# A change to a kernel

A Trainium2 kernel in raw Bass. Each change is traced through the code before it is run; then its result is given, and at the end why.

## The inputs

The reference program's inputs, by name, type and shape:

~~~text
x: float32 [256, 512]
src: int32 [4096]
dst: int32 [4096]
edge_weight: float32 [4096]
L0_gnn_weight: float32 [512, 512]
L0_gnn_bias: float32 [512]
L0_mix_Wq: float32 [512, 512]
L0_mix_bq: float32 [512]
L0_mix_Wk: float32 [512, 512]
L0_mix_bk: float32 [512]
L0_mix_Wv: float32 [512, 512]
L0_mix_bv: float32 [512]
L0_mix_Wp: float32 [512, 512]
L0_mix_bp: float32 [512]
L0_ffn_r_w1: float32 [512, 128]
L0_ffn_r_b1: float32 [128]
L0_ffn_r_w2: float32 [128, 3]
L0_ffn_r_b2: float32 [3]
L0_ffn_wq0: float32 [512, 512]
L0_ffn_wk0: float32 [512, 512]
L0_ffn_wv0: float32 [512, 512]
L0_ffn_wo0: float32 [512, 512]
L0_ffn_wq1: float32 [512, 512]
L0_ffn_wk1: float32 [512, 256]
L0_ffn_wv1: float32 [512, 256]
L0_ffn_wo1: float32 [512, 512]
L0_ffn_wq2: float32 [512, 512]
L0_ffn_wk2: float32 [512, 64]
L0_ffn_wv2: float32 [512, 64]
L0_ffn_wo2: float32 [512, 512]
L1_gnn_Wm: float32 [512, 256]
L1_gnn_bm: float32 [256]
L1_gnn_W1: float32 [512, 128]
L1_gnn_b1: float32 [128]
L1_gnn_gamma: float32 [128]
L1_gnn_beta: float32 [128]
L1_gnn_W2: float32 [128, 512]
L1_gnn_b2: float32 [512]
L1_mix_Wq: float32 [512, 512]
L1_mix_Wk: float32 [512, 512]
L1_mix_Wv: float32 [512, 512]
L1_mix_Wo: float32 [512, 512]
L1_mix_omega_q: float32 [64, 64]
L1_mix_omega_k: float32 [64, 64]
L1_ffn_router_w1: float32 [128, 512]
L1_ffn_router_b1: float32 [128]
L1_ffn_router_w2: float32 [8, 128]
L1_ffn_router_b2: float32 [8]
L1_ffn_norm_s_w: float32 [512]
L1_ffn_norm_s_b: float32 [512]
L1_ffn_norm_t_w: float32 [512]
L1_ffn_norm_t_b: float32 [512]
L1_ffn_sp_in_w: float32 [4, 1536, 512]
L1_ffn_sp_in_b: float32 [4, 1536]
L1_ffn_sp_out_w: float32 [4, 512, 512]
L1_ffn_sp_out_b: float32 [4, 512]
L1_ffn_tq_w: float32 [4, 512, 512]
L1_ffn_tq_b: float32 [4, 512]
L1_ffn_tk_w: float32 [4, 512, 512]
L1_ffn_tk_b: float32 [4, 512]
L1_ffn_tv_w: float32 [4, 512, 512]
L1_ffn_tv_b: float32 [4, 512]
L1_ffn_tp_w: float32 [4, 512, 512]
L1_ffn_tp_b: float32 [4, 512]
L1_ffn_cross_in_w: float32 [1536, 512]
L1_ffn_cross_in_b: float32 [1536]
L1_ffn_cross_out_w: float32 [512, 512]
L1_ffn_cross_out_b: float32 [512]
L1_ffn_norm_mlp_w: float32 [512]
L1_ffn_norm_mlp_b: float32 [512]
L1_ffn_mlp_w1: float32 [2048, 512]
L1_ffn_mlp_b1: float32 [2048]
L1_ffn_mlp_w2: float32 [512, 2048]
L1_ffn_mlp_b2: float32 [512]
~~~

## The kernel

This version passes the check below. Parts that the changes do not touch are left out, as marked.

~~~python
from contextlib import ExitStack
import numpy as np
import concourse.bass as bass
from concourse import mybir
ALU = mybir.AluOpType
ACT = mybir.ActivationFunctionType
AX = mybir.AxisListType
F32 = mybir.dt.float32
BF16 = mybir.dt.bfloat16
I32 = mybir.dt.int32
F32R = mybir.dt.float32r
P = 128
N = 256
D = 512
H = 8
NT = N // P
DC = D // P
HP = H // 2
# ... lines 19 to 29 left out
FC = 4 * D // P
# ... lines 31 to 34 left out
RAW = 12
# ... lines 36 to 55 left out
def pair_of(p):
    return [2 * p, 2 * p + 1] if 0 <= p < HP else []
def meanwhile(a, p):
    jobs = MEANWHILE.get(a, [])
    return jobs[0:2] if p == HP else jobs[2:] if p == HP + 1 else []
def both(*names):
    return [f"{n}.{t}" for n in names for t in range(2)]
# ... lines 63 to 83 stand in the diff
SPLIT_SCORES = ["ffn", "sp", "cr"]
LAST_JOB = {w: f"{w}.1" for w in WEIGHTS} | {"graph": "g.out.1"}
LAST_JOB |= {f"up_{i}": f"up.{2 * i + 1}" for i in range(4)} | {f"down_{i}": "down.1" for i in range(4)}
ROW_DONE = {"mix_k": "mix_k.1", "mix_v": "mix_v.1", "gnn": "mix_p.1", "mix_p": "mix_p.1", "graph_in": "g.hid",
            "graph_out": "g.out.1", "sp_v": "sp_v.1", "tm_v": "tm_v.1", "cr_v": "cr_v.1", "cr_o": "cr_o.1",
# ... lines 89 to 91 left out
def ring():
    first, width, holds, n = [], [], [], 0
# ... lines 94 to 104 left out
RING_AT, RING_WIDTH, RING_HOLDS = ring()
def loads_until(n):
    return sum(RING_HOLDS[m] is not None for m in range(n % RAW, n + 1, RAW))
def held_last(n):
    return next((RING_HOLDS[m] for m in range(n - RAW, -1, -RAW) if RING_HOLDS[m] is not None), None)
LOW_ON_VECTOR = [4 * WEIGHTS.index(w) + c for w, cs in (("mix_v", (1, 3)), ("mix_q", (1, 3)), ("ffn_q", (2, 3)),
# ... lines 111 to 117 stand in the diff
    with ExitStack() as ctx:
        def sb(name, shape, dt=F32):
            return ctx.enter_context(nc.sbuf_tensor(name, shape, dt))
        def sem(name):
            return ctx.enter_context(nc.semaphore(name))
# ... lines 123 to 129 left out
        XT = [sb(f"XT{i}", [P, DC, N], F32R) for i in range(2)]
        with ExitStack() as counting:
            hot_odd = counting.enter_context(nc.sbuf_tensor("hot_odd", [P, EG, 4, N], F32R))
        XT2 = [sb(f"XT2{i}", [P, DC, N], F32R) for i in range(2)]
        OT = [sb(f"OT{i}", [P, DC, N], F32R) for i in range(2)]
# ... lines 135 to 137 left out
        V = sb("V", [P, NT, HP, P + 1])
        O = sb("O", [P, NT, D])
        with ExitStack() as early:
            PR = early.enter_context(nc.sbuf_tensor("PR", [P, 4, NT * N], F32))
            PT = early.enter_context(nc.sbuf_tensor("PT", [P, 4, NT * N], F32))
# ... lines 143 to 149 left out
        big2 = sb("big2", [P, 1024])
# ... lines 151 to 154 left out
        ident = sb("ident", [P, P])
# ... lines 156 to 161 left out
        scol = sb("scol", [P, 3 * DC])
# ... lines 163 to 184 left out
        psum_ = sb("psum_", [P, H, NT])
        rprob = sb("rprob", [P, NT, H])
# ... lines 187 to 209 left out
        msg = XT2
        SP, TM = XT, XT2
# ... lines 212 to 215 left out
        banks = [ctx.enter_context(nc.psum_tensor(f"bank{i}", [P, 512], F32)) for i in range(8)]
        acc = banks[6:8]
# ... lines 218 to 222 left out
        split_high = sem("split_high")
        split_low = sem("split_low")
        q_high, q_low, k_high = sem("q_high"), sem("q_low"), sem("k_high")
        row_loaded = [sem(f"row_loaded{i}") for i in range(ROWS)]
        full = [sem(f"bank_full{i}") for i in range(ROTATING)]
        read = [sem(f"bank_read{i}") for i in range(ROTATING)]
        acc_full, acc_read = sem("acc_full"), sem("acc_read")
        x_loaded = [sem(f"x_loaded{t}") for t in range(NT)]
        edges_loaded, params_loaded = sem("edges_loaded"), sem("params_loaded")
        scol_loaded, tcol_loaded = sem("scol_loaded"), sem("tcol_loaded")
        consts = sem("consts")
        gate_max, gate_neg, gate_exp = sem("gate_max"), sem("gate_neg"), sem("gate_exp")
        hots_src, hots_squared, hots_weighted = sem("hots_src"), sem("hots_squared"), sem("hots_weighted")
        weight_parts, hots_copied = sem("weight_parts"), sem("hots_copied")
        hots_plain, hots_scaled = sem("hots_plain"), sem("hots_scaled")
        hots_used, counts_full, sums_full = sem("hots_used"), sem("counts_full"), sem("sums_full")
        dst_ready, sq_ready, row_sum, pool_read = sem("dst_ready"), sem("sq_ready"), sem("row_sum"), sem("pool_read")
        ln_var, ln_rstd, ln_out = sem("ln_var"), sem("ln_rstd"), sem("ln_out")
        biases_added, graph_biased = sem("biases_added"), sem("graph_biased")
# ... lines 242 to 248 stand in the diff
        def bank(job):
            return banks[TURN[job][1]]
        def filled(eng, job):
            eng.wait_ge(full[TURN[job][1]], TURN[job][0] + 1)
        def stored(eng, job):
            eng.wait_ge(read[TURN[job][1]], TURN[job][0] + 1)
        def full_of(job):
            return full[TURN[job][1]]
        def read_of(job):
            return read[TURN[job][1]]
        def quarter(w, c):
            return 4 * WEIGHTS.index(w) + c
        def low_ready(eng, k):
            if k in LOW_ON_VECTOR:
                eng.wait_ge(low_done[1], LOW_ON_VECTOR.index(k) + 1)
            else:
                eng.wait_ge(low_done[0], LOW_ON_POOL.index(k) + 1)
        def raw(k, choice=None):
            at = RING_AT[k] % RAW
# ... lines 268 to 270 left out
        def parts(k):
            i, c = divmod(k, 4)
            return wh[:, i % SPLIT, c, :], wl[:, i % SPLIT, c, :]
        def high_out(eng, job):
            eng.wait_ge(high_taken, HIGH.index(job) + 1)
# ... lines 276 to 288 left out
        def row(name):
            return rslot[:, BIAS_ROWS.index(name) % ROWS, :]
        def column(name, i=0):
            return col[:, COLS[name][0] + i:COLS[name][0] + i + 1]
        def by_pair(ap):
# ... lines 294 to 299 stand in the diff
            for t in range(NT):
                sp.dma_start(X[:, t, :], x[t * P:(t + 1) * P, :]).then_inc(x_loaded[t], 16)
            index = {}
            def load_row(name):
                i = BIAS_ROWS.index(name)
# ... lines 305 to 314 left out
            def load_quarter(w, c, choice=0):
                family, part = (w.split("_") + [""])[:2]
# ... lines 317 to 372 left out
        def _(pe):
            mm, transpose = nc.tensor.matmul, nc.tensor.transpose
            def take(job):
                turn, b = TURN[job]
                if turn:
                    pe.wait_ge(read[b], turn)
                return banks[b]
            def keep_warm(n, ps=acc[0]):
                for _ in range(n):
                    mm(ps[:, 0:P], ident[:, :], ident[:, :], start=True, stop=True)
# ... lines 383 to 391 left out
            def with_low(ps, w, src, t):
                for c in range(DC):
                    last = mm(ps[:, :], src[1][:, c, token(t)], parts(quarter(w, c))[0], start=False, stop=c == DC - 1)
                last.then_inc(full_of(f"{w}.{t}"), 1)
# ... lines 396 to 420 left out
            def per_token(w, src, t, turned=None):
                if turned:
                    high_out(pe, f"{turned}.{t}")
                ps = take(f"{w}.{t}")
                with_high(ps, w, src, t)
                if turned:
                    stored(pe, f"{turned}.{t}")
                with_low(ps, w, src, t)
            LAG = 2
            def both_tiles(w, src):
                pss = [take(f"{w}.{t}") for t in range(NT)]
                for c in range(DC + LAG):
# ... lines 433 to 442 left out
                    high, low = parts(quarter(w, b))
# ... lines 444 to 448 left out
            def routed_halves(w, src, high, low):
                pss = [take(f"{w}.{j}") for j in range(2)]
                def passes(c, w_part, x_part, begin=False, end=False):
                    for j in range(2):
# ... lines 453 to 456 left out
                        if end:
                            last.then_inc(full_of(f"{w}.{j}"), 1)
                high(0)
                for c in range(FETCHED):
                    pe.wait_ge(high_done, quarter(w, c) + 1)
# ... lines 462 to 468 left out
                high(1)
                low(1)
                for c in range(FETCHED, DC):
                    pe.wait_ge(high_done, quarter(w, c) + 1)
                    passes(c, 0, 0)
# ... lines 474 to 486 stand in the diff
                for i in range(2):
                    high(i)
                    for j in range(2):
                        features_with_high(pss[j], w, src, j, (2 * i, 2 * i + 1), i == 0)
                for i in range(2):
                    low(i)
                    if i == 0:
                        for j in range(2):
                            features_with_low(pss[j], w, src, j, (0, 1))
                for j in range(2):
                    features_with_low(pss[j], w, src, j, (2, 3)).then_inc(full_of(jobs[j]), 1)
            def two_chunks(prefix, src, n):
                pss = [take(f"{prefix}.{j}") for j in range(2)]
                for t in range(NT):
                    pe.wait_ge(ln_out, 2 * n + t + 1)
                    for j in range(2):
                        for f in range(2):
                            at = f * N + t * P
# ... lines 505 to 556 left out
            def linear_products(name, qphi, first):
                if name == "per":
                    keep_warm(5)
                pe.wait_ge(phi_ready, first + 4)
# ... lines 561 to 563 left out
                for t in range(NT):
                    for p in range(HP):
                        at = t * H + 2 * p
                        last = mm(ps[:, at:at + 2], qphi[:, p, token(t)], KS[:, p, :], start=True, stop=True)
                last.then_inc(full_of(f"{name}.den"), 1)
                for t in range(NT):
                    ps = take(f"{name}.num.{t}")
                    for p in range(HP):
                        last = mm(ps[:, token(p)], qphi[:, p, token(t)], KV[:, p, :], start=True, stop=True)
                    last.then_inc(full_of(f"{name}.num.{t}"), 1)
# ... lines 574 to 585 stand in the diff
            def router_hidden(n):
                pe.wait_ge(params_loaded, 16 * 7)
                pe.wait_ge(pool_read, 3 + n)
                ps = take(f"r{n}.hid")
                for c in range(DC):
                    last = mm(ps[:, 0:1], router_w[:, n, token(c)], pool_c[:, c:c + 1], start=c == 0, stop=c == DC - 1)
                last.then_inc(full_of(f"r{n}.hid"), 1)
            def router_logits(n):
# ... lines 594 to 596 left out
                mm(ps[0:1, 0:b - a], hid_c[:, :], col[:, a:b], start=True, stop=True)\
                    .then_inc(full_of(f"r{n}.out"), 1)
            def attention(name, behind_first_scores):
                a, causal = ATTENTIONS.index(name), name == "tm"
                def scores(pair):
# ... lines 602 to 608 left out
                    pss = [take(f"{name}.s{h}") for h in pair]
# ... lines 610 to 612 left out
                    if not causal:
                        for t in range(NT):
                            at, last_tile = slice(t * N, (t + 1) * N), t == NT - 1
                            for q, k in ((0, 0), (0, 1), (1, 0)):
                                for i in range(2):
                                    last = mm(pss[i][:, at], halves_of(QR[q], token(t))[i],
                                              halves_of(KR[k], slice(None))[i], start=t == q == k == 0, stop=q == 1,
                                              skip_group_check=True)
                                    if last_tile and q == 1:
                                        last.then_inc(full_of(f"{name}.s{pair[i]}"), 1)
# ... lines 623 to 627 left out
                    for i in range(2):
                        for t in range(NT):
                            last = mm(pss[i][:, t * N + t * P:t * N + (t + 1) * P], ident16[:, :], mask16[:, :],
                                      start=False, stop=True, skip_group_check=True)
                        last.then_inc(full_of(f"{name}.s{pair[i]}"), 1)
# ... lines 633 to 654 stand in the diff
                    if p == 0:
                        behind_first_scores()
                    for job in meanwhile(name, p):
# ... lines 658 to 676 stand in the diff
            transpose(take("gateT")[:, 0:P], gmax[:, 0:1].broadcast_to([P, P]), ident[:, :])\
                .then_inc(full_of("gateT"), 1)
            keep_warm(24)
            to_features("xT0", XN, LN_IN0)
# ... lines 681 to 717 left out
            for t in range(NT):
# ... lines 719 to 721 left out
                last.then_inc(full_of(f"adj.{t}"), 1)
# ... lines 723 to 729 left out
            def turned_whole(i):
                for t in range(NT):
                    stored(pe, f"xT1.{t}")
            routed_halves("ffn_q", XT, lambda i: None, turned_whole)
            for j in range(2):
                per_feature("ffn_k", XT, j)
            pe.wait_ge(att_ready, 1)
# ... lines 737 to 745 stand in the diff
            ps = take("g.feat")
            for t in range(NT):
                high_out(pe, f"xT2.{t}")
                for c in range(DC):
                    for i, part in enumerate(graph_w(c * N, N)):
                        mm(ps[:, t * N:(t + 1) * N], XT[0][:, c, token(t)], part, start=t == c == i == 0, stop=False,
                           skip_group_check=True)
# ... lines 753 to 759 left out
                    turn_tile("xT2", XN, LN_IN1, 1)
# ... lines 761 to 825 left out
            keep_warm(8)
            routed_halves("sp_q", XT, lambda i: pe.wait_ge(split_high, 1 + i), lambda i: pe.wait_ge(split_low, 2 + i))
            for j in range(2):
                per_feature("sp_k", XT, j)
# ... lines 830 to 852 stand in the diff
            fresh_features("up_0", ["up.0", "up.1"], XT, lambda i: pe.wait_ge(split_high, 9 + i),
                           lambda i: stored(pe, f"xT4.{i}"))
            for j in range(2, FC // 2):
                per_feature(f"up_{j // 2}", XT, j, f"up.{j}")
            for t in range(NT):
# ... lines 858 to 865 left out
                last.then_inc(full_of(f"down.{t}"), 1)
        @block.vector
        def _(dve):
            v = nc.vector
            steps = [0]
            def link(ins):
                steps[0] += 1
                ins.then_inc(dve_step, 1)
                dve.wait_ge(dve_step, steps[0])
# ... lines 875 to 903 left out
            def weight_low(w):
                for c in range(DC):
                    k = quarter(w, c)
                    if k in LOW_ON_VECTOR:
                        dve.wait_ge(high_done, k + 1)
                        hi, lo = parts(k)
                        v.tensor_tensor(lo, raw(k), hi.bitcast(F32), ALU.subtract).then_inc(low_done[1], 1)
            def turned_low(prefix, pair, t):
                job = f"{prefix}.{t}"
                high_out(dve, job)
                v.tensor_tensor(pair[1][:, :, token(t)], bank(job)[:, :].rearrange("p (c n) -> p c n", c=DC),
                                pair[0][:, :, token(t)].bitcast(F32), ALU.subtract).then_inc(read_of(job), 1)
# ... lines 916 to 919 left out
            def value_row(t, name):
                job = f"{name}.{t}"
                filled(dve, job)
                v.tensor_tensor(V[:, t, :, 0:P], by_pair(bank(job)[:, :]), by_pair(row_there(name)), ALU.add)\
                    .then_inc(read_of(job), 1)
# ... lines 925 to 943 left out
            def by_head(ap):
                return ap.rearrange("p (h d) -> p h d", h=H)
# ... lines 946 to 962 left out
            def route(n, k, groups):
                w = k * groups
                a, b = (0, K0) if n == 0 else (K0, K0 + 2 * K1)
                lg, pr, hit, at = r[:, 0:w], r[:, 8:8 + w], r[:, 16:16 + w], r[:, 24:24 + groups]
# ... lines 967 to 983 left out
            def spatial_low():
                for j in range(2):
                    job = f"sp_o.{j}"
                    dve.wait_ge(split_high, 5 + j)
                    for f in range(2):
                        c = 2 * j + f
                        last = v.scalar_tensor_tensor(SP[1][:, c, :], bank(job)[:, f * N:(f + 1) * N],
                                                      scol[:, 2 * DC + c:2 * DC + c + 1], SP[0][:, c, :].bitcast(F32),
                                                      ALU.add, ALU.subtract)
                    last.then_inc(read_of(job), 1)
            def attention(name, behind_first_scores):
                a, causal = ATTENTIONS.index(name), name == "tm"
                for p in range(HP + 1):
                    for h in pair_of(p):
                        filled(dve, f"{name}.s{h}")
                        ps = bank(f"{name}.s{h}")
                        if causal:
                            v.tensor_reduce(nmax[:, h, 0:1], ps[:, 0:P], AX.X, ALU.max, negate=True)
                            v.tensor_reduce(nmax[:, h, 1:2], ps[:, N:2 * N], AX.X, ALU.max, negate=True)\
                                .then_inc(score_max, 1)
                        else:
                            v.tensor_reduce(nmax[:, h, :], ps[:, :].rearrange("p (t n) -> p t n", t=NT), AX.X, ALU.max,
                                            negate=True).then_inc(score_max, 1)
                    if p == 0:
                        behind_first_scores()
                    for h in pair_of(p - 1):
# ... lines 1010 to 1023 stand in the diff
                v.tensor_tensor(X[:, t, :], bank(job)[:, :], X[:, t, :], ALU.add).then_inc(read_of(job), 1)
                stored(dve, job)
            def scaled_query(job, j, bias):
# ... lines 1027 to 1030 left out
                last.then_inc(read_of(job), 1)
            def query_low(name, j):
                dve.wait_ge(q_high, 2 * SPLIT_SCORES.index(name) + j + 1)
                v.tensor_tensor(chunks(QR[1], j), chunks(Q, j), chunks(QR[0], j).bitcast(F32), ALU.subtract)\
                    .then_inc(q_low, 1)
            def key_low(name, j, bias):
                job = f"{name}_k.{j}"
                dve.wait_ge(k_high, 2 * SPLIT_SCORES.index(name) + j + 1)
# ... lines 1039 to 1160 left out
            for j in range(2):
                job = f"ffn_q.{j}"
                dve.wait_ge(q_high, j + 1)
                v.scalar_tensor_tensor(chunks(QR[1], j), by_chunk(job), SCALE, chunks(QR[0], j).bitcast(F32), ALU.mult,
                                       ALU.subtract).then_inc(read_of(job), 1)
            for j in range(2):
                job = f"ffn_k.{j}"
                dve.wait_ge(k_high, j + 1)
                v.tensor_tensor(chunks(KR[1], j), by_chunk(job), chunks(KR[0], j).bitcast(F32), ALU.subtract)\
                    .then_inc(read_of(job), 1)
            def ffn_values():
                filled(dve, "ffn_v.1")
# ... lines 1173 to 1180 stand in the diff
                    turned_low("xT2", XT, 0)
                ln_apply(LN_IN1, t, X, XN)
            turned_low("xT2", XT, 1)
            filled(dve, "g.feat")
            brow = row_there("graph_in")
            v.tensor_tensor(mfeat, bank("g.feat")[:, :].rearrange("p (t n) -> p t n", t=NT),
                            brow[:, 0:N].unsqueeze(1).broadcast_to([P, NT, N]), ALU.add).then_inc(read_of("g.feat"), 1)
            for i in range(2):
                job = f"g.msg.{i}"
                high_out(dve, job)
                v.tensor_tensor(chunks(msg[1], i), by_chunk(job), chunks(msg[0], i).bitcast(F32), ALU.subtract)\
                    .then_inc(read_of(job), 1)
            filled(dve, "per_v.1")
            v.tensor_copy(V[:, 1, :, 0:P], by_pair(bank("per_v.1")[:, :])).then_inc(read_of("per_v.1"), 1)
# ... lines 1195 to 1210 left out
            def exp_in(u, f_job, n_job):
                filled(dve, f_job)
                v.tensor_scalar(PR[:, u, :], bank(f_job)[:, :], 50.0, None, ALU.min).then_inc(read_of(f_job), 1)
                filled(dve, n_job)
                v.tensor_scalar(PT[:, u, :], bank(n_job)[:, :], 1e-16, -0.5, ALU.max, ALU.mult)\
                    .then_inc(read_of(n_job), 1)
            def exp_out(u, dst):
                dve.wait_ge(phi_exp, 4 + u + 1)
                v.scalar_tensor_tensor(dst, PT[:, u, :], 1e-8, PR[:, u, :], ALU.max, ALU.mult).then_inc(phi_ready, 1)
            exp_in(0, "per.kf.0", "per.kn.0")
            exp_in(1, "per.kf.1", "per.kn.1")
            exp_in(2, "per.qf.0", "per.qn.0")
            exp_out(0, kphi_p[:, 0, :])
            exp_out(1, kphi_p[:, 1, :])
            exp_in(3, "per.qf.1", "per.qn.1")
            exp_out(2, qphi_p[:, 0:2, :].rearrange("p c n -> p (c n)"))
# ... lines 1227 to 1232 stand in the diff
                last = v.tensor_scalar(graph_out[:, t, :], graph_out[:, t, :], 0.0, valid[:, t:t + 1], ALU.max, ALU.mult)
            link(last)
            for t in range(NT):
                turned_low("per.oT", OT, t)
# ... lines 1237 to 1244 left out
            for t in range(NT):
                job = f"r1.xT.{t}"
                pool_tile(job).then_inc(read_of(job), 1)
# ... lines 1248 to 1257 left out
            for j in range(2):
                low_of(XT, chunks(xsf, j), j, 1 + j).then_inc(split_low, 1)
                scale_shift(f"xT3.{j}", xtf, j, "nt_w", "nt_b").then_inc(read_of(f"xT3.{j}"), 1)
            for w in ("sp_q", "sp_k"):
                weight_low(w)
            for j in range(2):
                low_of(XT2, chunks(xtf, j), j, 3 + j).then_inc(split_low, 1)
# ... lines 1265 to 1269 left out
            for j in range(2):
                key_low("sp", j, lambda c: scol[:, DC + c:DC + c + 1])
            value_row(0, "sp_v")
            attention("sp", lambda: value_row(1, "sp_v"))
# ... lines 1274 to 1287 stand in the diff
                job = f"tm_o.{j}"
                filled(dve, job)
                for f in range(2):
# ... lines 1291 to 1293 left out
                last.then_inc(read_of(job), 1)
            for j in range(2):
                stored(dve, f"tm_o.{j}")
                low_of(TM, chunks(tmf, j), j, 7 + j).then_inc(split_low, 1)
            for j in range(2):
                query_low("cr", j)
            for j in range(2):
# ... lines 1301 to 1308 stand in the diff
            for t in range(NT):
                job = f"cr_o.{t}"
                filled(dve, job)
                v.tensor_tensor(XN[:, t, :], bank(job)[:, :], XN[:, t, :], ALU.add).then_inc(read_of(job), 1)
# ... lines 1313 to 1316 left out
            scale_shift("xT4.1", xsf, 1, "nm_w", "nm_b").then_inc(full_form, 1)
            dve.wait_ge(split_high, 9)
            scale_shift("xT4.0", xsf, 0, "nm_w", "nm_b").then_inc(full_form, 1)
            dve.wait_ge(full_form, 4)
            for j in range(2):
                low_of(XT, chunks(xsf, j), j, 9 + j).then_inc(read_of(f"xT4.{j}"), 1)
# ... lines 1323 to 1334 left out
        def _(act):
# ... lines 1336 to 1379 left out
            def turned_high(prefix, pair, tiles=range(NT)):
                for t in tiles:
                    job = f"{prefix}.{t}"
                    filled(act, job)
                    if prefix == "xT1":
                        act.wait_ge(pool_read, t + 1)
                    s.copy(pair[0][:, :, token(t)], bank(job)[:, :].rearrange("p (c n) -> p c n", c=DC))\
                        .then_inc(high_taken, 1)
            def elu_exp(u):
                act.wait_ge(phi_in, u + 1)
                s.activation(PT[:, u, :], PT[:, u, :], ACT.Exp).then_inc(phi_exp, 1)
# ... lines 1391 to 1394 left out
            def attention(name, *meanwhile):
                a, causal = ATTENTIONS.index(name), name == "tm"
                quarters = [quarter(w, c) for w in meanwhile for c in range(DC)]
                for h in range(H):
                    act.wait_ge(score_max, H * a + h + 1)
                    if h >= 4:
                        filled(act, f"{name}.t{h - 4}")
                    for t in range(NT):
                        keys = P if causal and t == 0 else N
                        last = s.activation(PR[:, h % 4, t * N:t * N + keys], bank(f"{name}.s{h}")[:, t * N:t * N + keys],
# ... lines 1405 to 1416 stand in the diff
                last = s.activation(flat(dst), bank(job)[:, :], ACT.Copy, scale=SCALE)
                if square is not None:
                    last = s.activation(flat(square), bank(job)[:, :], ACT.Square, scale=SCALE)
                last.then_inc(read_of(job), 1)
            def query_high(name):
                for j in range(2):
                    stored(act, f"{name}_q.{j}")
                    s.copy(QR[0][:, 2 * j:2 * j + 2, :], Q[:, 2 * j:2 * j + 2, :]).then_inc(q_high, 1)
            def key_high(name, bias):
                for j in range(2):
                    filled(act, f"{name}_k.{j}")
                    shifted(f"{name}_k.{j}", KR[0], bias, j).then_inc(k_high, 1)
            def take_whole(job, dst, view=lambda ap: ap):
                filled(act, job)
                s.copy(dst, view(bank(job)[:, :])).then_inc(read_of(job), 1)
# ... lines 1432 to 1482 left out
            for j in range(2):
                filled(act, f"ffn_k.{j}")
                s.copy(KR[0][:, 2 * j:2 * j + 2, :].rearrange("p c n -> p (c n)"), bank(f"ffn_k.{j}")[:, :])\
                    .then_inc(k_high, 1)
            take_whole("attT", attT[:, :, :].rearrange("p t n -> p (t n)"))
            weight_high("ffn_o")
# ... lines 1489 to 1495 stand in the diff
            take_whole("per_v.0", V[:, 0, :, 0:P], by_pair)
            for j in range(2):
                scaled(f"per_k.{j}", K, j, ksq)
            for i in range(2):
                job = f"g.msg.{i}"
                filled(act, job)
                s.copy(msg[0][:, 2 * i:2 * i + 2, :].rearrange("p c n -> p (c n)"), bank(job)[:, :]).then_inc(high_taken, 1)
# ... lines 1503 to 1526 left out
            for j in range(2):
                stored(act, f"xT3.{j}")
                s.copy(XT2[0][:, 2 * j:2 * j + 2, :], xtf[:, 2 * j:2 * j + 2, :]).then_inc(split_high, 1)
# ... lines 1530 to 1534 left out
            weight_high("tm_k")
            attention("sp", "tm_v", "sp_o")
            act.wait_ge(tcol_loaded, 16)
            for j in range(2):
# ... lines 1539 to 1550 stand in the diff
                stored(act, f"tm_o.{j}")
                s.copy(TM[0][:, 2 * j:2 * j + 2, :], tmf[:, 2 * j:2 * j + 2, :]).then_inc(split_high, 1)
            weight_high("cr_o")
# ... lines 1554 to 1560 stand in the diff
                if j == 1:
                    act.wait_ge(full_form, 3)
                shifted(f"xT4.{j}", XT[0], lambda c: column("nm_b", c), j, lambda c: column("nm_w", c))\
                    .then_inc(split_high, 1)
            for j in range(FC // 2):
# ... lines 1566 to 1572 left out
                last.then_inc(read_of(job), 1)
# ... lines 1574 to 1576 left out
        def _(pool):
# ... lines 1578 to 1592 left out
            def weight_low(w, choice=None):
                for c in range(DC):
                    k = quarter(w, c)
                    if k in LOW_ON_POOL:
                        pool.wait_ge(high_done, k + 1)
# ... lines 1598 to 1603 stand in the diff
                    e = n * EG + c
                    g.tensor_scalar(hots(n)[0][:, c, 0, :], iota16[:, :], edge_f[:, 0, e:e + 1], None, ALU.is_equal)\
                        .then_inc(hots_src, 1)
# ... lines 1607 to 1645 left out
            pool.wait_ge(dinv_ready, 1)
            rsqrt(LN_FFN)
            pool.wait_ge(route_ready, 1)
# ... lines 1649 to 1654 stand in the diff
            slot = BIAS_ROWS.index("graph_out")
            pool.wait_ge(row_loaded[slot % ROWS], 16 * (slot // ROWS + 1))
            for t in range(NT):
# ... lines 1658 to 1660 left out
                pool.wait_ge(graph_biased, t + 1)
            weight_low("per_o")
            rsqrt(LN_X3)
# ... lines 1664 to 1672 stand in the diff
def chunked(w):
    k, n = w.shape
    return w.reshape(k // P, P, n).transpose(1, 0, 2).reshape(P, k // P * n)
def by_column(b):
    return b.reshape(-1, P).T
def kernel(**inputs):
# ... lines 1679 to 1682 left out
    def heads(w):
# ... lines 1684 to 1688 left out
    for j, part in enumerate("qkv"):
# ... lines 1690 to 1738 left out
~~~

## The check

Each version is built for the chip and then run in the instruction-level simulator with its race detector on. The run must end, and the outputs must be finite and agree with the reference within bounds. A version can fail by a data race, a semaphore race, a deadlock, NaN or inf, wrong values, a read of memory that it has not written, or a refusal by the build. The simulator fills memory that was never written with NaN and refuses most reads of bytes that still belong to an earlier tile.

## Change 1, to the kernel above

~~~diff
--- before.py
+++ after.py
@@ -63,21 +63,20 @@
 def attention_jobs(a):
     out = []
     for p in range(HP + 2):
-        out += [f"{a}.s{h}" for h in pair_of(p)] + meanwhile(a, p) + [f"{a}.t{h}" for h in pair_of(p - 1)]
-        if p == 0:
-            out += both("sp.oT") if a == "tm" else [f"{a}_v.1"]
+        out += [f"{a}.s{h}" for h in pair_of(p)] + [f"{a}_v.1"][0:p == 0] + meanwhile(a, p)
+        out += [f"{a}.t{h}" for h in pair_of(p - 1)] + [f"{a}.r{p - HP + 1}"][0:HP - 1 <= p <= HP]
     return out
 JOBS = (["gateT"] + both("xT0", "mix_v", "mix_k", "mix_q", "gnn") + both("mix.kv") + ["mix.den"]
         + both("mix.num", "mix.oT") + ["cntT"] + both("mix_p", "adj")
         + both("xT1") + ["r0.hid", "r0.out"] + both("ffn_q", "ffn_k") + ["attT", "ffn_v.0"]
-        + attention_jobs("ffn") + both("ffn.oT", "ffn_o")
+        + attention_jobs("ffn") + both("ffn_o")
         + ["xT2.0", "g.feat", "per_v.0", "xT2.1"] + both("per_k", "g.msg") + ["per_v.1", "g.hid"] + both("per_q")
         + ["g.zT"] + both("per.kf", "per.kn", "per.qf", "per.qn", "g.out")
         + both("per.kv") + ["per.den"] + both("per.num", "per.oT", "per_o")
         + both("r1.xT") + ["r1.hid", "r1.out"] + both("xT3", "sp_q", "sp_k") + ["sp_v.0"]
-        + attention_jobs("sp") + ["tm_k.1"] + both("tm_v") + attention_jobs("tm")
-        + both("cr_q", "tm.oT", "tm_o", "cr_k") + ["cr_v.0"] + attention_jobs("cr")
-        + both("cr.oT", "cr_o", "xT4") + [f"up.{j}" for j in range(FC // 2)] + both("down"))
+        + attention_jobs("sp") + ["tm_k.1"] + ["tm_v.0"] + attention_jobs("tm")
+        + both("cr_q", "tm_o", "cr_k") + ["cr_v.0"] + attention_jobs("cr")
+        + both("cr_o", "xT4") + [f"up.{j}" for j in range(FC // 2)] + both("down"))
 ROTATING = 6
 TURN = {name: divmod(i, ROTATING) for i, name in enumerate(JOBS)}
 ATTENTIONS = ["ffn", "sp", "tm", "cr"]
@@ -111,7 +110,7 @@
                                                         ("ffn_k", (1, 3)), ("per_o", (1,)), ("sp_q", (2, 3)),
                                                         ("sp_k", (1, 3))) for c in cs]
 LOW_ON_POOL = [k for k in range(4 * len(WEIGHTS)) if k not in LOW_ON_VECTOR]
-HIGH = both("xT0", "mix.oT", "xT1", "ffn.oT", "xT2", "g.msg", "per.oT", "sp.oT", "tm.oT", "cr.oT")
+HIGH = both("xT0", "mix.oT", "xT1", "xT2", "g.msg", "per.oT")
 LN_IN0, LN_FFN, LN_IN1, LN_GRAPH, LN_X3, LN_Z, LN_MLP = range(7)
 def build(nc, x, edges, gate, cols, rows, router_rows, routers, omegas, weights, ffn_w, sp_w, tm_w,
           sp_cols, tm_cols, sp_row, tm_row, out):
@@ -242,7 +241,8 @@
         deg_ready, dinv_ready = sem("deg_ready"), sem("dinv_ready")
         adj_ready, att_ready = sem("adj_ready"), sem("att_ready")
         phi_in, phi_exp, phi_ready = sem("phi_in"), sem("phi_exp"), sem("phi_ready")
-        score_max = sem("score_max")
+        score_max, sums_inverted = sem("score_max"), sem("sums_inverted")
+        heads_high, heads_low = sem("heads_high"), sem("heads_low")
         logit_max, logit_exp, route_ready = sem("logit_max"), sem("logit_exp"), sem("route_ready")
         out_ready, out_stored = sem("out_ready"), sem("out_stored")
         dve_step = sem("dve_step")
@@ -294,6 +294,8 @@
             return ap.rearrange("p (h n) -> p h n", h=HP)
         def token(t):
             return slice(t * P, (t + 1) * P)
+        def spread(j):
+            return big2[:, j * 512:(j + 1) * 512].rearrange("p (t n) -> p t n", t=NT)
         block = ctx.enter_context(nc.Block())
         @block.sync
         def _(sp):
@@ -474,13 +476,30 @@
                     passes(c, 0, 1)
                     low_ready(pe, quarter(w, c))
                     passes(c, 1, 0, end=c == DC - 1)
-            def per_feature(w, src, j, job=None, turned=None):
+            def heads_there(part, name, j):
+                pe.wait_ge(part, 2 * ATTENTIONS.index(name) + j + 1)
+            def projected(w, name):
+                pss = [take(f"{w}.{t}") for t in range(NT)]
+                def with_heads_high(t, j):
+                    heads_there(heads_high, name, j)
+                    for c in (2 * j, 2 * j + 1):
+                        low_ready(pe, quarter(w, c))
+                        for i, part in enumerate(parts(quarter(w, c))):
+                            mm(pss[t][:, :], OT[0][:, c, token(t)], part, start=c == i == 0, stop=False)
+                for t in range(NT):
+                    with_heads_high(t, 0)
+                for t in range(NT):
+                    with_heads_high(t, 1)
+                    for j in range(2):
+                        heads_there(heads_low, name, j)
+                    with_low(pss[t], w, OT, t)
+            def per_feature(w, src, j, job=None, heads=None):
                 ps = take(job or f"{w}.{j % 2}")
-                if turned:
-                    high_out(pe, f"{turned}.1")
+                if heads:
+                    heads_there(heads_high, heads, 1)
                 features_with_high(ps, w, src, j, range(DC), True)
-                for t in range(NT) if turned else []:
-                    stored(pe, f"{turned}.{t}")
+                if heads:
+                    heads_there(heads_low, heads, 1)
                 features_with_low(ps, w, src, j, range(DC)).then_inc(full_of(job or f"{w}.{j % 2}"), 1)
             def fresh_features(w, jobs, src, high, low):
                 pss = [take(job) for job in jobs]
@@ -574,12 +593,7 @@
             def heads_to_features(name):
                 for t in range(NT):
                     ps = take(f"{name}.oT.{t}")
-                    if t == 0 and name in ("ffn", "cr"):
-                        keep_warm(4, ps)
-                    if name in ATTENTIONS:
-                        pe.wait_ge(acc_read, 1 + 2 * ATTENTIONS.index(name) + t + 1)
-                    else:
-                        stored(pe, f"{name}.num.{t}")
+                    stored(pe, f"{name}.num.{t}")
                     for c in range(DC):
                         last = transpose(ps[:, token(c)], O[:, t, token(c)], ident[:, :])
                     last.then_inc(full_of(f"{name}.oT.{t}"), 1)
@@ -633,22 +647,33 @@
                 def turn_probs(h):
                     stored(pe, f"{name}.s{h}")
                     ps = take(f"{name}.t{h}")
-                    for i, (k, q) in enumerate([(0, 0), (0, 1), (1, 1)] + [(1, 0)] * (not causal)):
+                    for i, (k, q) in enumerate([(0, 0), (0, 1)] + [(1, 0)] * (not causal) + [(1, 1)]):
                         last = transpose(ps[:, token(i)], PR[:, h % 4, q * N + k * P:q * N + (k + 1) * P], ident[:, :])
                     last.then_inc(full_of(f"{name}.t{h}"), 1)
-                def values(h):
-                    stored(pe, f"{name}.t{h}")
-                    if h == 0:
+                def values(p):
+                    for h in pair_of(p):
+                        stored(pe, f"{name}.t{h}")
+                    if p == 0:
                         for t in range(NT):
                             stored(pe, f"{name}_v.{t}")
-                    pt, lo = PT[:, h % 4, :], 64 * (h % 2)
+                    at = p % 2 * N
                     for t in range(NT):
-                        o = acc[t][:, 64 * h:64 * h + 64]
-                        first = pt[:, token(t)]
-                        last = mm(o, first, V[:, 0, h // 2, lo:lo + 64], start=True, stop=causal and t == 0)
-                        if not (causal and t == 0):
-                            last = mm(o, pt[:, token(3 - t)], V[:, 1, h // 2, lo:lo + 64], start=False, stop=True)
-                    return last
+                        skip = P if causal and t == 1 else 0
+                        for i, h in enumerate(pair_of(p)):
+                            s = slice(64 * i, 64 * i + 64)
+                            last = mm(acc[p // 2][s, at + skip:at + N], V[:, t, p, s],
+                                      PT[:, h % 4, t * N:(t + 1) * N - skip], start=at == t == 0,
+                                      stop=at > 0 and t == NT - 1, skip_group_check=True)
+                    if at:
+                        last.then_inc(acc_full, 1)
+                def spread_sums(j):
+                    pe.wait_ge(sums_inverted, 2 * a + j + 1)
+                    ps = take(f"{name}.r{j}")
+                    for p in (2 * j, 2 * j + 1):
+                        for t in range(NT):
+                            at = p % 2 * N + t * P
+                            last = transpose(ps[:, at:at + P], spread(j)[:, t, token(p % 2)], ident[:, :])
+                    last.then_inc(full_of(f"{name}.r{j}"), 1)
                 for p in range(HP + 2):
                     if p < HP:
                         scores(pair_of(p))
@@ -658,19 +683,18 @@
                         w, j = job.split(".")
                         if job == "tm_q.0":
                             pe.wait_ge(split_low, 5)
-                        if job == "sp_o.0":
-                            for t in range(NT):
-                                stored(pe, f"sp.oT.{t}")
-                        per_feature(w, XT2 if name == "sp" else OT, int(j))
+                        per_feature(w, XT2 if name == "sp" else OT, int(j), heads="sp" if w == "sp_o" else None)
                     if p == 1:
                         pe.wait_ge(acc_read, 1 + NT * a)
                         pe.wait_ge(row_sum, 1)
-                    for i in range(2):
-                        for h in pair_of(p - 1)[i:i + 1]:
-                            turn_probs(h)
-                        for h in pair_of(p - 2)[i:i + 1]:
-                            last = values(h)
-                last.then_inc(acc_full, 1)
+                    for h in pair_of(p - 1):
+                        turn_probs(h)
+                    if p == HP - 1:
+                        spread_sums(0)
+                    if p >= 2:
+                        values(p - 2)
+                    if p == HP:
+                        spread_sums(1)
             pe.wait_ge(consts, FIRST_CONSTS)
             keep_warm(8)
             pe.wait_ge(gate_max, 1)
@@ -737,9 +761,7 @@
             turn_table("attT", att)
             per_token("ffn_v", XT, 0)
             attention("ffn", lambda: per_token("ffn_v", XT, 1))
-            heads_to_features("ffn")
-            for t in range(NT):
-                per_token("ffn_o", OT, t, "ffn.oT")
+            projected("ffn_o", "ffn")
             for c in range(DC):
                 low_ready(pe, quarter("graph", c))
             turn_tile("xT2", XN, LN_IN1, 0)
@@ -830,23 +852,17 @@
             per_token("sp_v", XT, 0)
             attention("sp", lambda: per_token("sp_v", XT, 1))
             per_feature("tm_k", XT2, 1)
-            for t in range(NT):
-                per_token("tm_v", XT2, t)
-            attention("tm", lambda: heads_to_features("sp"))
-            def spatial_low(i):
-                if i == 0:
-                    heads_to_features("tm")
-                stored(pe, f"sp_o.{i}")
-            fresh_features("cr_q", ["cr_q.0", "cr_q.1"], SP, lambda i: pe.wait_ge(split_high, 5 + i), spatial_low)
-            for j in range(2):
-                per_feature("tm_o", OT, j, turned="tm.oT")
+            per_token("tm_v", XT2, 0)
+            attention("tm", lambda: per_token("tm_v", XT2, 1))
+            fresh_features("cr_q", ["cr_q.0", "cr_q.1"], SP, lambda i: pe.wait_ge(split_high, 5 + i),
+                           lambda i: stored(pe, f"sp_o.{i}"))
+            for j in range(2):
+                per_feature("tm_o", OT, j, heads="tm")
             fresh_features("cr_k", ["cr_k.0", "cr_k.1"], TM, lambda i: pe.wait_ge(split_high, 7 + i),
                            lambda i: pe.wait_ge(split_low, 6 + i))
             per_token("cr_v", TM, 0)
             attention("cr", lambda: per_token("cr_v", TM, 1))
-            heads_to_features("cr")
-            for t in range(NT):
-                per_token("cr_o", OT, t, "cr.oT")
+            projected("cr_o", "cr")
             keep_warm(8)
             two_chunks("xT4", ZN, LN_MLP)
             keep_warm(3)
@@ -1010,14 +1026,18 @@
                         w = 3 * P if causal else 4 * P
                         filled(dve, f"{name}.t{h}")
                         v.tensor_copy(PT[:, h % 4, 0:w], bank(f"{name}.t{h}")[:, 0:w]).then_inc(read_of(f"{name}.t{h}"), 1)
+                        if h in (3, H - 2):
+                            j, hs = h // 4, slice(h // 4 * 4, h // 4 * 4 + 4)
+                            stored(dve, f"{name}.s{4 * j + 3}")
+                            link(v.reciprocal(rprob[:, :, hs].rearrange("p t h -> p h t"), psum_[:, hs, :]))
+                            v.tensor_copy(spread(j).rearrange("p t (h n) -> p t h n", n=64),
+                                          rprob[:, :, hs].unsqueeze(3).broadcast_to([P, NT, 4, 64])).then_inc(sums_inverted, 1)
                 if name == "tm":
                     spatial_low()
-                stored(dve, f"{name}.s{H - 1}")
-                link(v.reciprocal(rprob[:, :, :].rearrange("p t h -> p h t"), psum_[:, :, :]))
-                dve.wait_ge(acc_full, a + 1)
-                for t in range(NT):
-                    v.tensor_tensor(by_head(O[:, t, :]), by_head(acc[t][:, :]),
-                                    rprob[:, t, :].unsqueeze(2).broadcast_to([P, H, 64]), ALU.mult).then_inc(acc_read, 1)
+                for j in range(2):
+                    dve.wait_ge(acc_full, 2 * a + j + 1)
+                    stored(dve, f"{name}.r{j}")
+                    v.tensor_tensor(O[:, j, :], acc[j][:, :], O[:, j, :], ALU.mult).then_inc(acc_read, 1)
             def add_to_x(job):
                 t = int(job[-1])
                 filled(dve, job)
@@ -1173,8 +1193,6 @@
                 v.tensor_copy(V[:, 1, :, 0:P], by_pair(bank("ffn_v.1")[:, :])).then_inc(read_of("ffn_v.1"), 1)
             attention("ffn", ffn_values)
             for t in range(NT):
-                turned_low("ffn.oT", OT, t)
-            for t in range(NT):
                 add_to_x(f"ffn_o.{t}")
                 ln_stats(LN_IN1, t, X)
                 if t:
@@ -1227,6 +1245,7 @@
             diagonals("per")
             exp_out(3, qphi_p[:, 2:4, :].rearrange("p c n -> p (c n)"))
             weight_low("per_o")
+            dve.wait_ge(heads_low, 2)
             linear_out("per")
             for t in range(NT):
                 dve.wait_ge(graph_biased, t + 1)
@@ -1274,14 +1293,8 @@
             dve.wait_ge(tcol_loaded, 16)
             for j in range(2):
                 scaled_query(f"tm_q.{j}", j, lambda c: tcol[:, c:c + 1])
-            for t in range(NT):
-                value_row(t, "tm_v")
-            def spatial_turned():
-                for t in range(NT):
-                    turned_low("sp.oT", OT, t)
-            attention("tm", spatial_turned)
-            for t in range(NT):
-                turned_low("tm.oT", OT, t)
+            value_row(0, "tm_v")
+            attention("tm", lambda: value_row(1, "tm_v"))
             for j in range(2):
                 scaled_query(f"cr_q.{j}", j, lambda c: column("cr_bq", c))
             for j in range(2):
@@ -1301,8 +1314,6 @@
                 key_low("cr", j, lambda c: column("cr_bk", c))
             value_row(0, "cr_v")
             attention("cr", lambda: value_row(1, "cr_v"))
-            for t in range(NT):
-                turned_low("cr.oT", OT, t)
             for t in range(NT):
                 last = v.tensor_tensor(XN[:, t, :], XN[:, t, :], row_there("cr_o"), ALU.add)
             link(last)
@@ -1405,12 +1416,26 @@
                                             ACT.Exp, bias=nmax[:, h, t:t + 1], accum_out=psum_[:, h, t:t + 1])
                     last.then_inc(read_of(f"{name}.s{h}"), 1)
                     round_quarter(quarters[h])
+                if name == "tm":
+                    spatial_high()
+                act.wait_ge(heads_low, 2 * a)
+                for j in range(2):
+                    job = f"{name}.r{j}"
+                    filled(act, job)
+                    s.copy(O[:, j, :], bank(job)[:, :]).then_inc(read_of(job), 1)
+                for j in range(2):
+                    act.wait_ge(acc_read, 1 + NT * a + j + 1)
+                    s.copy(OT[0][:, 2 * j:2 * j + 2, :].rearrange("p c n -> p (c n)"), O[:, j, :]).then_inc(heads_high, 1)
             def shifted(job, dst, bias, j, scale=1.0):
                 for f in range(2):
                     c = 2 * j + f
                     last = s.activation(dst[:, c, :], bank(job)[:, f * N:(f + 1) * N], ACT.Identity, bias=bias(c),
                                         scale=scale if isinstance(scale, float) else scale(c))
                 return last
+            def spatial_high():
+                for j in range(2):
+                    filled(act, f"sp_o.{j}")
+                    shifted(f"sp_o.{j}", SP[0], lambda c: scol[:, 2 * DC + c:2 * DC + c + 1], j).then_inc(split_high, 1)
             def scaled(job, dst, j, square=None):
                 filled(act, job)
                 flat = lambda ap: ap[:, 2 * j:2 * j + 2, :].rearrange("p c n -> p (c n)")
@@ -1489,7 +1514,6 @@
             weight_high("graph")
             take_whole("ffn_v.0", V[:, 0, :, 0:P], by_pair)
             attention("ffn", "per_k", "per_v")
-            turned_high("ffn.oT", OT)
             turned_high("xT2", XT, [0])
             weight_high("per_q")
             turned_high("xT2", XT, [1])
@@ -1539,12 +1563,7 @@
                 filled(act, f"tm_k.{j}")
                 shifted(f"tm_k.{j}", K, lambda c: tcol[:, DC + c:DC + c + 1], j).then_inc(read_of(f"tm_k.{j}"), 1)
             weight_high("cr_q")
-            turned_high("sp.oT", OT)
             attention("tm", "tm_o", "cr_k")
-            for j in range(2):
-                filled(act, f"sp_o.{j}")
-                shifted(f"sp_o.{j}", SP[0], lambda c: scol[:, 2 * DC + c:2 * DC + c + 1], j).then_inc(split_high, 1)
-            turned_high("tm.oT", OT)
             weight_high("cr_v")
             query_high("cr")
             for j in range(2):
@@ -1554,7 +1573,6 @@
             key_high("cr", lambda c: column("cr_bk", c))
             weight_high("up_0")
             attention("cr", "up_1", "up_2")
-            turned_high("cr.oT", OT)
             weight_high("up_3")
             for j in range(2):
                 filled(act, f"xT4.{j}")
@@ -1598,6 +1616,11 @@
                         hi, lo = parts(k)
                         g.tensor_tensor(lo, raw(k, choice), hi.bitcast(F32), ALU.subtract).then_inc(low_done[0], 1)
                         low_ready(pool, k)
+            def heads_lows(name):
+                for j in range(2):
+                    pool.wait_ge(heads_high, 2 * ATTENTIONS.index(name) + j + 1)
+                    high, low = [part[:, 2 * j:2 * j + 2, :].rearrange("p c n -> p (c n)") for part in OT]
+                    g.tensor_tensor(low, O[:, j, :], high.bitcast(F32), ALU.subtract).then_inc(heads_low, 1)
             def source_hots(n, cs=range(EG)):
                 hots_free(pool, n)
                 for c in cs:
@@ -1649,6 +1672,7 @@
             weight_low("ffn_q", g.value_load(ridx[0:1, 0:1], min_val=0, max_val=K0 - 1))
             for w in ("ffn_k", "ffn_v", "ffn_o", "graph", "per_k", "per_v"):
                 weight_low(w)
+            heads_lows("ffn")
             rsqrt(LN_IN1)
             weight_low("per_q")
             rsqrt(LN_GRAPH)
@@ -1664,9 +1688,15 @@
             rsqrt(LN_Z)
             pool.wait_ge(route_ready, 2)
             weight_low("sp_q", g.value_load(ridx[0:1, 2:3], min_val=0, max_val=K1 - 1))
-            for w in ("sp_k", "sp_v", "tm_q", "tm_k", "tm_v", "sp_o", "cr_q", "tm_o", "cr_k", "cr_v", "cr_o",
-                      "up_0", "up_1", "up_2"):
+            for w in ("sp_k", "sp_v", "tm_q", "tm_k", "tm_v", "sp_o"):
                 weight_low(w)
+            heads_lows("sp")
+            for w in ("cr_q", "tm_o", "cr_k"):
+                weight_low(w)
+            heads_lows("tm")
+            for w in ("cr_v", "cr_o", "up_0", "up_1", "up_2"):
+                weight_low(w)
+            heads_lows("cr")
             rsqrt(LN_MLP)
             for w in ("up_3", "down_0", "down_1", "down_2", "down_3"):
                 weight_low(w)
~~~

### Trace

1. Hunks in order:
   - `attention_jobs`, `JOBS`: `{a}_v.1` follows `s0, s1`; `r0`, `r1` are added; `ffn/sp/tm/cr.oT` go; `tm_v.1` moves into the attention.
   - `HIGH`: four pairs go.
   - Semaphores `sums_inverted`, `heads_high`, `heads_low`; view `spread(j)` over `big2`.
   - PE: `projected`, `per_feature(heads=)`, `heads_to_features`, `turn_probs` order, `values(p)`, `spread_sums`, loop order, callers.
   - DVE: reciprocals at h=3 and 6, spreading, multiply into `O`; `turned_low` calls removed; `wait_ge(heads_low, 2)` before `linear_out("per")`.
   - ACT: `r` to `O`, `O` to `OT[0]`; `spatial_high` moved. Pool: `heads_lows`, writing `OT[1]`.

2. Job order against PE. `r{p - HP + 1}` exists for p=3 (`r0`) and p=4 (`r1`). PE takes at p=3: s6, s7, t4, t5, r0; at p=4: meanwhile, t6, t7, r1; at p=5: remaining meanwhile. The list agrees. `[0:p == 0]` is a legal slice with a bool.

3. Bank turns, without meanwhile: s0=0, s1=1, v.1=2, s2=3, s3=4, t0=5, t1=6, s4=7, s5=8, t2=9, t3=10, s6=11, s7=12, t4=13, t5=14, r0=15, t6=16, t7=17, r1=18. Each take needs the job six back. r0 needs t2, copied at DVE p=2. t7 needs s6, whose exp needs only t2 filled. r1 needs s7, needing t3 filled. `ffn_o.0`=19 needs t4. xT2.0=21 needs r0 read, which ACT does after its exps. No loop of waits.

4. sp and tm. For sp, tm_q.0=16, tm_q.1=17, t6=18, t7=19, r1=20, tm_k.0=21, tm_k.1=22, tm_v.0=23, tm.s0=24, tm.s1=25, tm_v.1=26. tm_k.0 needs r0 read by ACT, whose earlier `wait_ge(heads_low, 2)` is met since ffn. tm_k.1 needs tm_q.0 read by DVE after `values(3)`, which PE issues before tm_k.1. tm_v.1 needs r1 read. For tm: r0=39, sp_o=40 and 41, r1=44, cr_q=45 and 46. cr_q.0 needs r0; ACT first does `spatial_high`, whose sp_o jobs precede t6 on PE. cr_q.1 needs sp_o.0 read by `spatial_low`, which waits only on `split_high` 5 and 6. It runs through.

5. Does `spread_sums` hang? r0 waits `2*a+1`, incremented at DVE h=3 after `stored(s3)`. r1 waits `2*a+2`, incremented at h=6 after `stored(s7)`. The s7 exp needs score_max 8, issued at DVE p=3, and t3. Neither needs r0, r1 or t7, so both fire.

6. Can Pool stop the weight chain? Pool waits for ffn heads after per_v, the last weight ACT rounds in that attention; for sp after sp_o; for tm after cr_k; for cr after up_2. These are the final weights rounded before each `heads_high`. The waits fall after the lows that ACT could depend on through the raw ring. The `SPLIT` value is left out; the new tm_v.1 sits at PE p=0 and needs no exp result, so rounding tm_o or cr_k behind it can proceed.

7. Accumulation flags. `start=at == t == 0`: pair 0 or 2, t=0 starts for i=0 on partitions 0-63 and i=1 on 64-127. The Trainium skill's PSUM page says `first_mm` clears the whole bank on the written quadrants only, so the two starts do not touch each other. Pair 1 at columns 256-511 starts with clear bits and overwrites, then t=1 accumulates. No start falls between in that acc bank in the printed code. `keep_warm` defaults to `acc[0]`; its printed use after `projected("cr_o")` is behind `heads_high`, hence behind `acc_read`.

8. Operands. `V[:, t, p, s]` is K=128, M=64; rhs has 256 columns, or 128 for causal t=1. Causal transposes put (k0,q0), (k0,q1), (k1,q1) at 0, 128, 256: t=0 reads 0:256, t=1 reads 256:384 into at+128. Non-causal puts (1,0), (1,1) at 256:512, read whole. Output partition starts 0 and 64 are legal column tiles. The sums and destination shapes agree.

9. Head layout. `spread(j)` holds per token tile four heads times 64. `token(p % 2)` picks two heads; the transpose gives rows (i, 64) and columns `p%2*N + t*P`, the layout of `acc[j]`. Flat `O[:, j, :]` copied to chunks 2j, 2j+1 of `OT` yields features 128p. Correct. The multiply has a single PSUM input.

10. `PT` reuse: t4 overwrites slot 0, last read by `values(0)` at PE p=2; turn 4 comes at p=3. The page on TensorE has matmuls completing in program order, so `filled(t4)` covers it. t6 against `values(1)`: p=4 after p=3. `PR` keeps `filled(t{h-4})`.

11. `O` reuse. ACT copies r0 over O after `heads_low >= 2*a`, covering Pool; DVE's multiply waits `stored(r_j)`. `linear_out("per")` has its new wait of 2. Before ffn, O was read by mix.oT transposes, already seen by ACT through `filled`. For sp, per.oT likewise.

12. `OT` in tm: acc_full 5 fires at PE p=3, before sp_o reads OT at p=4. Can ACT overwrite `OT[0]` early? `spatial_high` does `filled(act, sp_o.j)` first for both j, so those reads are over. Pool waits `heads_high`, behind it.

13. Counts: acc_full increments at p=1 and 3, giving 2a+1, 2a+2; acc_read 1+2a+1, +2; heads 2a+1, +2. `per_feature` asks for 2a+2 of each, `projected` both j in turn. Each new semaphore has a single incrementing engine. HIGH order matches ACT's xT2, g.msg, per.oT.

14. `big2` across attentions: spread(j) is rewritten after PE's transposes, since DVE waited `stored(r_j)`. Other users of `big2` sit in left-out lines and cannot be judged. `rprob` is read after `link`.

15. Removed waits: PE's `high_out`/`stored` on oT become heads waits; V for tm_v.1 keeps `stored(tm_v.t)` in `values(0)`. XT2 is rewritten as TM only after tm_o.

16. Nothing printed fails. The riskiest access is ACT's write of `OT[0]` in tm beside sp_o's reads, closed by `filled(act, f"sp_o.{j}")`. The remaining doubt lies in unseen `big2` users. The forecast is that the check will pass.

Verdict before the run: it passes the check (chance of passing: 80 in 100).

### Result

The version passed the check.

## Why change 1 passed

A near version deadlocked:

~~~text
DeadlockException: Deadlock detected!
simulate(): machine quiescent with 18 timeline(s) still parked — deadlock:
  core 0 I-2672: parked on SemWait { wait: SyncWait { sync_type: semaphore, id: 137, ant_name: Some("bank_read5"), wait_mode: sem_ge_imm, wait_value: Some(23), wait_reg: None }, receive_overhead_ns: 12 }
  core 0 I-4107: parked on SemWait { wait: SyncWait { sync_type: semaphore, id: 117, ant_name: Some("split_high"), wait_mode: sem_ge_imm, wait_value: Some(5), wait_reg: None }, receive_overhead_ns: 7 }
[cut]
~~~

From that version to this one:

~~~diff
--- before.py
+++ after.py
@@ -1417,4 +1417,6 @@
                     last.then_inc(read_of(f"{name}.s{h}"), 1)
                     round_quarter(quarters[h])
+                if name == "tm":
+                    spatial_high()
                 act.wait_ge(heads_low, 2 * a)
                 for j in range(2):
@@ -1422,6 +1424,4 @@
                     filled(act, job)
                     s.copy(O[:, j, :], bank(job)[:, :]).then_inc(read_of(job), 1)
-                if name == "tm":
-                    filled(act, "sp_o.1")
                 for j in range(2):
                     act.wait_ge(acc_read, 1 + NT * a + j + 1)
@@ -1433,4 +1433,8 @@
                                         scale=scale if isinstance(scale, float) else scale(c))
                 return last
+            def spatial_high():
+                for j in range(2):
+                    filled(act, f"sp_o.{j}")
+                    shifted(f"sp_o.{j}", SP[0], lambda c: scol[:, 2 * DC + c:2 * DC + c + 1], j).then_inc(split_high, 1)
             def scaled(job, dst, j, square=None):
                 filled(act, job)
@@ -1561,7 +1565,4 @@
             weight_high("cr_q")
             attention("tm", "tm_o", "cr_k")
-            for j in range(2):
-                filled(act, f"sp_o.{j}")
-                shifted(f"sp_o.{j}", SP[0], lambda c: scol[:, 2 * DC + c:2 * DC + c + 1], j).then_inc(split_high, 1)
             weight_high("cr_v")
             query_high("cr")
~~~

The place most easily broken is the tm attention, where ACT and DVE now need each other. DVE runs `spatial_low()`, whose first wait is `split_high` 5, before the multiplies that increment `acc_read`. ACT now waits `acc_read` before writing `OT[0]`. The order holds because ACT calls `spatial_high()` first. It needs only `filled(act, f"sp_o.{j}")`, and PE issues those jobs without needing that `acc_read`. The same `filled` waits show sp_o's reads of OT are over before OT is rewritten.

The near version kept that second protection with `filled(act, "sp_o.1")`, but produced `split_high` only after `attention("tm", ...)`. ACT then waited for `acc_read`, DVE for `split_high` 5. The message shows `split_high` 5, which is likely DVE's. The other, `bank_read5` 23, is likely PE's `take("cr_q.1")`: counted over JOBS with two sp_o and three tm_q/tm_k meanwhile jobs, cr_q.1 is index 143 (turn 23, bank 5). It needs the read of sp_o.0 (137), which `spatial_low` gives. ACT's wait is cut from the message.

The kernel before the change ran the same `spatial_low`, but ACT had no `acc_read` wait before its sp_o copies. The deciding rule comes from the code: a wait must not stand, on its own in-order queue, ahead of the increment that its producer needs.

The trace in hindsight. The forecast was right. Step 4 decided it ("ACT first does `spatial_high`"), with step 12 for OT. Step 4 did not say that ACT's `acc_read` wait would close a cycle with `spatial_low`, the near version's fault, so the order's reason was only partly given.

Step 3, "whose exp needs only t2 filled", is false: `act.wait_ge(score_max, H * a + h + 1)` also stands there, 8a+7 for h=6. Its conclusion holds. Step 5's "Neither needs r0, r1 or t7" is too wide: the second `sums_inverted` increment stands behind `filled` of t6, which PE issues after `spread_sums(0)`, so it does need r0. r0 itself needs neither t6 nor r1, so both still fire.

Steps 4 and 6 rested on left-out lines (MEANWHILE, the ring, `SPLIT`); step 14 left `big2` open. The pass settles these for the simulator; no chip run is shown.

To carry over. When a consumer's wait is added to one engine's queue, check that every increment the producer needs beforehand from that same queue, here `split_high` for `spatial_low` ahead of `acc_read`, is issued before the wait.
